# A change to a kernel

A Trainium2 kernel in raw Bass. Each change is traced through the code before it is run; then its result is given, and at the end why.

## The inputs

From the reference program:

~~~python
kernel_name = 'mk_adj_ffn_d1_adj_r2_8df035'
_drawn_inputs = setup_inputs
def setup_inputs(seed: int=0):
    np.random.seed(seed)
    _w = jnp.asarray
    def _rec_inputs():
        import jax
        import jax.numpy as jnp
        _gk = jax.random.key(seed)
        x = 4.136e-05 + 0.9999 * jax.random.normal(jax.random.fold_in(_gk, 1), (4096, 256), jnp.float32)
        _a = jax.random.bernoulli(jax.random.fold_in(_gk, 2), 0.000488281, (4096, 4096))
        _a = jnp.logical_or(_a, jnp.swapaxes(_a, -1, -2))
        _a = jnp.logical_or(_a, jnp.eye(4096, dtype=bool))
        _af = _a.astype(jnp.float32)
        adj = _af
        return (x, adj)
    x, adj = _rec_inputs()
    def _L0_gnn_setup():
        import jax, jax.numpy as jnp
        import numpy as np
        N = 8192
        D_IN = 256
        D_OUT = 256
        AVG_DEG = 32.0
        key = jax.random.key(seed)
        k1, k2, k3, k4 = jax.random.split(key, 4)
        p = AVG_DEG / N
        adjacency = (jax.random.uniform(k1, (N, N)) < p).astype(jnp.float32)
        adjacency = jnp.maximum(adjacency, adjacency.T)
        node_degree = jnp.sum(adjacency, axis=1, keepdims=True) + 1.0
        x = jax.random.normal(k2, (N, D_IN), dtype=jnp.float32)
        W = jax.random.normal(k3, (D_IN, D_OUT), dtype=jnp.float32) * (1.0 / np.sqrt(D_IN))
        b = jax.random.normal(k4, (D_OUT,), dtype=jnp.float32) * 0.01
        return {'x': x, 'adjacency': adjacency, 'node_degree': node_degree, 'W': W, 'b': b}
    _L0_gnn_all = _L0_gnn_setup()
    _L0_gnn_in = {k: v for k, v in _L0_gnn_all.items() if k in ('W', 'b')}
    del _L0_gnn_all
    def _L0_ffn_setup():
        import jax, jax.numpy as jnp
        import numpy as np
        IN_DIM = 256
        HID = 512
        E = 16
        TOPK = 2
        key = jax.random.key(seed)
        ks = jax.random.split(key, 8)
        s = 0.02
        x = jax.random.normal(ks[0], (4, 1024, IN_DIM), dtype=jnp.float32)
        Wr = jax.random.normal(ks[1], (IN_DIM, E), dtype=jnp.float32) * s
        br = jnp.zeros((E,), dtype=jnp.float32)
        W1 = jax.random.normal(ks[2], (E, IN_DIM, HID), dtype=jnp.float32) * s
        b1 = jnp.zeros((E, HID), dtype=jnp.float32)
        W2 = jax.random.normal(ks[3], (E, HID, IN_DIM), dtype=jnp.float32) * s
        b2 = jnp.zeros((E, IN_DIM), dtype=jnp.float32)
        return {'x': x, 'Wr': Wr, 'br': br, 'W1': W1, 'b1': b1, 'W2': W2, 'b2': b2}
    _L0_ffn_all = _L0_ffn_setup()
    _L0_ffn_in = {k: v for k, v in _L0_ffn_all.items() if k in ('Wr', 'br', 'W1', 'b1', 'W2', 'b2')}
    del _L0_ffn_all
    return {'x': x, 'adj': adj, 'L0_gnn_W': _L0_gnn_in['W'], 'L0_gnn_b': _L0_gnn_in['b'], 'L0_ffn_Wr': _L0_ffn_in['Wr'], 'L0_ffn_br': _L0_ffn_in['br'], 'L0_ffn_W1': _L0_ffn_in['W1'], 'L0_ffn_b1': _L0_ffn_in['b1'], 'L0_ffn_W2': _L0_ffn_in['W2'], 'L0_ffn_b2': _L0_ffn_in['b2']}
def setup_inputs(seed=0):
    import zlib
    import numpy as np
    out = dict(_drawn_inputs(seed))
    spreads = {'L0_ffn_br': (0.0, 0.287), 'L0_ffn_b1': (0.0, 0.8), 'L0_ffn_b2': (0.0, 0.272)}
    factors = {'L0_gnn_b': 8.0}
    for name, (base, spread) in spreads.items():
        noise = np.random.default_rng([zlib.crc32(name.encode()), seed]).standard_normal(out[name].shape)
        drawn = base * np.exp(spread * noise) if base else spread * noise
        out[name] = jnp.asarray(drawn.astype(out[name].dtype))
    for name, factor in factors.items():
        out[name] = (out[name] * factor).astype(out[name].dtype)
    return out
~~~

## The kernel

This version passes the check below. Parts that the changes do not touch are left out, as marked.

~~~python
from contextlib import ExitStack
import numpy as np
import concourse.bass as bass
from concourse import mybir
ALU = mybir.AluOpType
ACT = mybir.ActivationFunctionType
AX_X = mybir.AxisListType.X
F32 = mybir.dt.float32
F16 = mybir.dt.float16
I32 = mybir.dt.int32
U32 = mybir.dt.uint32
P = 128
N = 4096
D = 256
E = 16
H = 512
TOPK = 2
T = N // P
DC = D // P
HC = H // P
CH = 4
CW = N // CH
JC = CW // P
G = 2 * CH
XC = CH
XT = T // XC
HW = D + 2
EPS = 1e-5
CAP = N
BLOCKS = N * TOPK // P + E - 1
U = 8
ROUNDS = (BLOCKS + U - 1) // U
SPARE = ROUNDS * U - N * TOPK // P
PLACES = E * CAP + SPARE * P
LW = 16
SX = 2.0 ** 11
SW = 2.0 ** 8
SH = 2.0 ** 6
def build(nc, x, adj, gnn_W, gnn_b, Wr, br, W1, b1, W2, b2, out):
    ctx = ExitStack()
    def sb(name, shape, dt):
        return ctx.enter_context(nc.sbuf_tensor(name, shape, dt))
    def sem(name):
        return ctx.enter_context(nc.semaphore(name))
    feats = nc.dram_tensor("feats", (N + P, 2 * D), F32, kind="Internal").ap()
    lists = nc.dram_tensor("lists", (PLACES, LW), I32, kind="Internal").ap()
    results = nc.dram_tensor("results", (TOPK * N + P, D), F32, kind="Internal").ap()
    w1h = sb("w1h", [P, E * DC * H], F16)
    w1l = sb("w1l", [P, E * DC * H], F16)
    w2h = sb("w2h", [P, E * HC * D], F16)
# ... lines 51 to 70 stand in the diff
    wg = sb("wg", [P, DC, D], F32)
    gb = sb("gb", [P, D], F32)
# ... lines 73 to 78 stand in the diff
    ones16 = sb("ones16", [P, P], F16)
    iota_e = sb("iota_e", [P, E], F32)
    iota_p = sb("iota_p", [P, 1], F32)
    thr = sb("thr", [P, T], F32)
    mhalf = sb("mhalf", [P, XT], F32)
    zrow = hl[:, :, :].rearrange("p a b -> p (a b)").bitcast(F32)
    mean = sb("mean", [P, T], F32)
    rstd = sb("rstd", [P, T], F32)
# ... lines 87 to 92 stand in the diff
    eT = sb("eT", [P, D], F32)
    x1, xf = pooled, xs
    pay = sb("pay", [P, 2 * D], F16)
    base = sb("base", [P, 2, D], F32)
# ... lines 97 to 106 left out
    i8 = sb("i8", [P, 8], U32)
    sc = sb("sc", [P, 8], F32)
# ... lines 109 to 116 stand in the diff
    posf = sb("posf", [P, 2], F32)
    posi = sb("posi", [P, 2], I32)
    tok = sb("tok", [P, TOPK, 2], F32)
    tok_step = sb("tok_step", [P, TOPK, 2], F32)
    place = sb("place", [P, 2, LW], I32)
    cnt = sb("cnt", [P, E], F32)
# ... lines 123 to 137 stand in the diff
    q_o = banks[6:8]
    S = {}
    def ev(name):
        if name not in S:
            S[name] = sem(name)
        return S[name]
    def after(eng, name, t):
# ... lines 145 to 156 stand in the diff
    def landed4(eng, sems, q, r):
        eng.wait_ge(sems[r % 4], (q * (U // 4) + r // 4 + 1) * 16)
    def landed(eng, sems, q, r):
        eng.wait_ge(sems[r], (q + 1) * 16)
    FC = N // P // 4
    y_v = results[0:TOPK * N, :].rearrange("(p k j) d -> p k (j d)", p=P, k=FC)
    out_v = out.rearrange("(p k j) d -> p k (j d)", p=P, k=FC)
    ybuf = [w2h[:, :].bitcast(F32)[:, k * 8 * D:(k + 1) * 8 * D] for k in range(4)]
    obuf = [w2l[:, :].bitcast(F32)[:, k * 4 * D:(k + 1) * 4 * D] for k in range(4)]
    x_v = x.rearrange("(n p) d -> p n d", p=P)
    consts = [(wg[:, :, :], gnn_W.rearrange("(c p) n -> p c n", p=P)),
              (wr[:, :, :], Wr.rearrange("(c p) n -> p c n", p=P)),
              (b2s[:, :], b2),
              (gb[:, :], gnn_b.rearrange("(a d) -> a d", a=1).broadcast_to([P, D])),
              (brb[:, :], br.rearrange("(a d) -> a d", a=1).broadcast_to([P, E]))]
# ... lines 172 to 181 left out
    def is_(t, cond):
        return cond(t) if isinstance(t, int) else True
    def over_blocks(eng, step):
        for r in range(U):
            step(0, r)
# ... lines 187 to 193 stand in the diff
    def exists(q, r):
        return not isinstance(q, int) or 0 <= U * q + r < BLOCKS
    def blk(q, r):
        return q * U + r
# ... lines 198 to 261 stand in the diff
        with sp.Fori(1, ROUNDS - 1) as q:
            for r in range(U):
                load_list(q, r)
        for r in range(BLOCKS - U * (ROUNDS - 1)):
            load_list(ROUNDS - 1, r)
# ... lines 267 to 281 stand in the diff
    def _(pe):
        def transposes(t, c):
            pe.wait_ge(ev("cast"), t * CH + c + 1)
# ... lines 285 to 302 left out
        def logits(s):
            after(pe, "xf_T_copied", s)
            if is_(s, lambda s: s >= 1):
                after(pe, "run_counted", s - 1)
            for c in range(DC):
# ... lines 308 to 322 stand in the diff
            has_s = is_(s, lambda s: 0 <= s < T)
            has_r = is_(r, lambda r: 0 <= r < T)
            for g in range(G):
                c, half = divmod(g, 2)
                if has_t and not half:
# ... lines 328 to 330 left out
                        transposes(t2, c2)
# ... lines 332 to 338 stand in the diff
                        both = [lambda: pe.matmul(ps_acc[odd][:, 0:D + 1], w, xh[:, j, 0:D + 1],
# ... lines 340 to 351 left out
                if g == 3 and has_s:
# ... lines 353 to 360 stand in the diff
        transposes(0, 0)
        transposes(0, 1)
# ... lines 363 to 380 stand in the diff
                low = xgT[:, r % 2, D + c * P:D + (c + 1) * P]
# ... lines 382 to 387 left out
        def hidden_T(q, r):
            after(pe, "gelued", blk(q, r))
            if not isinstance(q, int) or blk(q, r) >= 2:
                after(pe, "low_cut", blk(q, r) - 2)
            for c in range(HC):
                mm = pe.transpose(q_g[r % 2][:, c * P:(c + 1) * P], hg[r % 2][:, c * P:(c + 1) * P], id32[:, :])
            mm.then_inc(ev("hidden_T"), 1)
        def expert_out(q, r):
            after(pe, "low_cut", blk(q, r))
# ... lines 397 to 426 stand in the diff
        def cast(t, c):
            landed(act, a_in, t, c)
            if is_(t, lambda t: t * CH + c >= 2):
                act.wait_ge(ev("transposed"), t * CH + c - 1)
            act.activation(a16[:, c % 2, :], abuf[:, c * CW:(c + 1) * CW], ACT.Copy).then_inc(ev("cast"), 1)
# ... lines 432 to 446 left out
        def high_part(s):
# ... lines 448 to 450 left out
            act.activation(pay[:, 0:D], xf[:, :], ACT.Copy).then_inc(ev("high_made"), 1)
        def exps(s):
# ... lines 453 to 473 stand in the diff
            has_r = is_(r, lambda r: 0 <= r < T)
            for g in range(G):
                if g == 0 and has_r:
                    copy_xf_T(r)
                if g % 2 == 0:
                    t2, c2 = step_up(t, g // 2, 3)
                    if is_(t2, lambda t2: t2 < T):
                        cast(t2, c2)
                if g == 1 and has_r:
                    exps(r)
# ... lines 484 to 494 stand in the diff
            step(i * 2, 0, i)
# ... lines 496 to 498 left out
        def gelu(q, r):
            after(act, "biased", blk(q, r))
            if not isinstance(q, int) or blk(q, r) >= 2:
                after(act, "hidden_T", blk(q, r) - 2)
            act.activation(hg[r % 2], hb[r % 2], ACT.Gelu).then_inc(ev("gelued"), 1)
        def cut_high(q, r):
            after(act, "hidden_T", blk(q, r))
            if not isinstance(q, int) or blk(q, r) >= 2:
                after(act, "expert_out", blk(q, r) - 2)
# ... lines 508 to 517 stand in the diff
        V = dve
        def tile_of(c):
            return (xin if c < 2 else xin2), (c % 2) * XT
        def stats(c):
# ... lines 522 to 529 left out
            V.tensor_tensor(mean[:, c * XT:(c + 1) * XT], m_e, m_o, ALU.add).then_inc(ev("mean_sum"), 1)
# ... lines 531 to 536 stand in the diff
            V.tensor_tensor(dif8[:, :], dif8[:, :], dif8[:, :], ALU.mult).then_inc(ev("dif2"), 1)
            after(V, "dif2", c)
            after(V, "var_sum", c)
            V.scalar_tensor_tensor(out=var8[:, c, :], in0=dif8[:, :], scalar=D / 4.0, in1=var8[:, c, :],
                                   op0=ALU.mult, op1=ALU.add).then_inc(ev("var_made"), 1)
            after(V, "var_made", c)
            V.tensor_scalar(var8[:, c, :], var8[:, c, :], 1.0 / D, EPS, ALU.mult, ALU.add)\
# ... lines 544 to 557 stand in the diff
            V.wait_ge(ev("transposed"), t * CH + c + 1)
# ... lines 559 to 571 stand in the diff
                after(V, "xf_T", s - 1)
# ... lines 573 to 601 left out
        def norm_x1(s, odd):
            after(V, "x1_rstd", s)
            V.tensor_scalar(xf[:, :], x1[:, :], mv[:, 0:1], vr[:, 1:2], ALU.subtract, ALU.mult)\
             .then_inc(ev("xf_made"), 1)
            after(V, "xf_made", s)
            if is_(s, lambda s: s >= 2):
                V.wait_ge(ev("base_out"), (s - 1) * 16)
            V.scalar_tensor_tensor(out=base[:, odd, :], in0=xf[:, :], scalar=1.0 / SX, in1=x1[:, :],
                                   op0=ALU.mult, op1=ALU.add).then_inc(ev("residual_made"), 1)
        def top1(s):
            after(V, "logits", s)
            V.scalar_tensor_tensor(out=lg[:, :], in0=ps_S[:, 0:E], scalar=1.0 / SX, in1=brb[:, :],
                                   op0=ALU.mult, op1=ALU.add).then_inc(ev("lg_made"), 1)
# ... lines 615 to 618 left out
        def top2(s):
# ... lines 620 to 635 left out
            V.tensor_scalar(sc[:, 5:7], p8[:, 0:2], sc[:, 4:5], None, ALU.mult).then_inc(ev("top_w"), 1)
            after(V, "top_if", s)
            V.tensor_scalar(oh[:, 0, :], iota_e[:, :], i2[:, 0:1], None, ALU.is_equal).then_inc(ev("hot0"), 1)
            V.tensor_scalar(oh[:, 1, :], iota_e[:, :], i2[:, 1:2], None, ALU.is_equal).then_inc(ev("hot1"), 1)
# ... lines 640 to 650 stand in the diff
            after(V, "place_base", s)
            V.tensor_tensor(run[:, :], ps_S[:, 2 * E:3 * E], run[:, :], ALU.add).then_inc(ev("run_counted"), 1)
# ... lines 653 to 663 left out
            after(V, "place1", s)
# ... lines 665 to 675 stand in the diff
            s, r = t - 1, t - 2
            has_s = is_(s, lambda s: 0 <= s < T)
            has_r = is_(r, lambda r: 0 <= r < T)
            for g in range(G):
                if g % 2 == 0:
                    t2, c2 = step_up(t, g // 2, 1)
                    if is_(t2, lambda t2: t2 < T and (t2, c2) != (0, 1)):
                        copy_chunk(t2, c2)
                if g == 0 and has_s:
                    pool_x(s, 1 - odd)
                if g == 1 and has_r:
                    top1(r)
                if g == 2 and has_r:
                    top2(r)
                if g == 4 and has_s:
                    graph_add(s, 1 - odd)
                if g == 5 and has_r:
# ... lines 693 to 700 stand in the diff
                               op0=ALU.mult, op1=ALU.add).then_inc(ev("table_step"), 1)
        V.wait_ge(ev("table_step"), 1)
        V.wait_ge(ev("w_cut"), T)
        V.tensor_tensor(over, cnt[:, :].unsqueeze(2).broadcast_to([P, E, T]),
                        thr[:, :].unsqueeze(1).broadcast_to([P, E, T]), ALU.is_gt).then_inc(ev("table_step"), 1)
# ... lines 706 to 713 stand in the diff
        V.wait_ge(ev("table_step"), 5)
        V.tensor_scalar(cum[:, :], cum[:, :], iota_p[:, 0:1], None, ALU.is_le).then_inc(ev("table_step"), 1)
        V.wait_ge(ev("table_step"), 6)
        V.tensor_reduce(tbl[:, 0:1], cum[:, :], AX_X, ALU.add).then_inc(ev("table_step"), 1)
# ... lines 718 to 734 stand in the diff
            if not isinstance(q, int) or blk(q, r) >= 2:
# ... lines 736 to 742 stand in the diff
            V.scalar_tensor_tensor(out=hb[r % 2], in0=q_h[r % 2][:, :], scalar=1.0 / (SX * SW),
                                   in1=b1all[:, bass.ds(e * H, H)],
                                   op0=ALU.mult, op1=ALU.add).then_inc(ev("biased"), 1)
        def cut_low(q, r):
            after(V, "high_cut", blk(q, r))
            V.scalar_tensor_tensor(out=hl[:, r % 2, :], in0=q_g[r % 2][:, :], scalar=SH, in1=hh[:, r % 2, :],
                                   op0=ALU.mult, op1=ALU.subtract).then_inc(ev("low_cut"), 1)
        def weigh(q, r):
            after(V, "expert_out", blk(q, r))
# ... lines 752 to 770 stand in the diff
            if k >= 4:
# ... lines 772 to 776 left out
    def _(pool):
        L = pool
# ... lines 779 to 781 left out
        L.affine_select(out=id32[:, :], in_=id32[:, :], compare_op=ALU.not_equal, fill=1.0, base=0,
                        pattern=[[-1, P]], channel_multiplier=1).then_inc(ev("p_id32"), 1)
        L.wait_ge(ev("p_id32"), 2)
        L.tensor_copy(id16[:, :], id32[:, :]).then_inc(ev("constants"), 1)
        L.wait_ge(ev("p_ones16"), 1)
        L.affine_select(out=before[:, :], in_=ones16[:, :], compare_op=ALU.is_gt, fill=0.0, base=0,
                        pattern=[[1, P]], channel_multiplier=-1).then_inc(ev("constants"), 1)
# ... lines 789 to 798 left out
        L.iota(run[:, :], [[CAP, E]], base=0, channel_multiplier=0, allow_small_or_imprecise_dtypes=True)\
         .then_inc(ev("constants"), 1)
        L.iota(thr[:, :], [[P, T]], base=0, channel_multiplier=0, allow_small_or_imprecise_dtypes=True)\
# ... lines 802 to 837 stand in the diff
            n = DC * H
# ... lines 839 to 848 left out
        def list_tokens(s):
# ... lines 850 to 853 left out
            for k in range(TOPK):
                L.indirect_dma_start(lists, bass.IndirectOffsetOnAxis(ap=posi[:, k:k + 1].bitcast(U32), axis=0),
                                     place[:, k, :], None).then_inc(ev("listed"), 16)
        def store_base(s, odd):
            after(L, "base_made", s)
            L.dma_start(feats[bass.ds(s * P, P), D:2 * D], base[:, odd, :]).then_inc(ev("base_out"), 16)
        def step(t, odd, e):
            s, r = t - 1, t - 2
            if is_(t, lambda t: t < T):
                cut_weights(t, odd, e)
            if is_(s, lambda s: 0 <= s < T):
                rstd1(s)
            if is_(r, lambda r: 0 <= r < T):
                list_tokens(r)
            if is_(s, lambda s: 0 <= s < T):
                store_feats(s)
            if is_(r, lambda r: 0 <= r < T):
# ... lines 871 to 911 stand in the diff
_OUTS = [((N, D), 'float32')]
# ... lines 913 to 930 left out
~~~

## The check

Each version is built for the chip and then run in the instruction-level simulator with its race detector on. The run must end, and the outputs must be finite and agree with the reference within bounds. A version can fail by a data race, a semaphore race, a deadlock, NaN or inf, wrong values, a read of memory that it has not written, or a refusal by the build. The simulator fills memory that was never written with NaN and refuses most reads of bytes that still belong to an earlier tile.

## Change 1, to the kernel above

~~~diff
--- before.py
+++ after.py
@@ -51,20 +51,19 @@
     w2l = sb("w2l", [P, E * HC * D], F16)
     xin = w2h[:, :].bitcast(F32).rearrange("p (n d) -> p n d", d=D)
     xin2 = w2l[:, :].bitcast(F32).rearrange("p (n d) -> p n d", d=D)
-    pads = w1l[:, :].bitcast(I32).rearrange("p (q w) -> p q w", w=LW)
-    pads2 = w1h[:, 0:SPARE * LW * 2].bitcast(I32).rearrange("p (q w) -> p q w", w=LW)
+    pads = w1l[:, (E * DC * H - 2 * P * LW):].bitcast(I32).rearrange("p (q w) -> p q w", w=LW)
     xparts = sb("xparts", [P, T * (HW + D)], F16)
     xh = xparts[:, 0:T * HW].rearrange("p (n w) -> p n w", w=HW)
     xl = xparts[:, T * HW:T * (HW + D)].rearrange("p (n w) -> p n w", w=D)
     b1all = xparts[:, 0:2 * E * H].bitcast(F32)
     abuf = sb("abuf", [P, CH * CW], F32)
-    xg = [abuf[:, k * 2 * D:(k + 1) * 2 * D] for k in range(4)]
+    xg = [abuf[:, k * 2 * D:(k + 1) * 2 * D] for k in range(U)]
     xg16 = [g[:, 0:D].bitcast(F16) for g in xg]
-    hb = [abuf[:, 8 * D + k * H:8 * D + (k + 1) * H] for k in range(2)]
-    hg = [abuf[:, 12 * D + k * H:12 * D + (k + 1) * H] for k in range(2)]
     a16 = sb("a16", [P, 2, CW], F16)
     at = sb("at", [P, 2, CW], F16)
     wst = sb("wst", [P, DC * H], F32)
+    hb = [a16[:, k, :].bitcast(F32) for k in range(2)]
+    hg = [wst[:, k * H:(k + 1) * H] for k in range(2)]
     xgT, hh = at[:, :, 0:2 * D], at[:, :, 2 * D:2 * D + H]
     hl = sb("hl", [P, 2, H], F16)
     info = sb("info", [P, U, 3], I32)
@@ -73,6 +72,9 @@
     wr = sb("wr", [P, DC, E], F32)
     brb = sb("brb", [P, E], F32)
     b2s = sb("b2s", [E, D], F32)
+    b2l = sb("b2l", [E, D], F16)
+    b2hl = sb("b2hl", [2 * E, D], F16)
+    sel = sb("sel", [2 * E, E], F16)
     id32 = sb("id32", [P, P], F32)
     id16 = sb("id16", [P, P], F16)
     before = sb("before", [P, P], F16)
@@ -87,6 +89,8 @@
     st6 = sb("st6", [P, XC, XT, 6], F32)
     var8 = sb("var8", [P, XC, XT], F32)
     dif8 = sb("dif8", [P, XT], F32)
+    minus = sb("minus", [P, T], F32)
+    shift0 = sb("shift0", [P, T], F32)
     xt = sb("xt", [P, 2, D], F32)
     xs = sb("xs", [P, D], F32)
     pooled = sb("pooled", [P, D], F32)
@@ -109,8 +113,6 @@
     i2 = sb("i2", [P, 2], F32)
     oh = sb("oh", [P, 2, E], F32)
     msk = sb("msk", [P, E], F16)
-    cmb = sb("cmb", [P, E], F32)
-    cT = sb("cT", [E, P], F32)
     run = sb("run", [P, E], F32)
     posb = sb("posb", [P, E], F32)
     junk = sb("junk", [P, 2, E], F32)
@@ -123,15 +125,14 @@
     nblk = sb("nblk", [P, E], F32)
     cum = sb("cum", [P, E], F32)
     tbl = sb("tbl", [P, 8], F32)
-    tabi = sb("tabi", [P, 2], I32)
-    tab = wst[0:1, E * T + E * E:E * T + E * E + 2 * P].bitcast(I32)
+    tab = pay[0:1, :].bitcast(I32)
     over = wst[:, 0:E * T].rearrange("p (e m) -> p e m", m=T)
-    tri = wst[:, E * T:E * T + E * E].rearrange("p (e f) -> p e f", f=E)
+    tri = st6.rearrange("p c k s -> p (c k s)").bitcast(F16)[:, 0:E * E].rearrange("p (e f) -> p e f", f=E)
     tmp3 = wst[:, 0:E * E].rearrange("p (e f) -> p e f", f=E)
     banks = [ctx.enter_context(nc.psum_tensor(f"bank{i}", [P, 512], F32)) for i in range(8)]
     ps_tp = [b[:, :].bitcast(F16) for b in banks[0:2]]
     ps_acc = banks[2:4]
-    ps_T, ps_Z, ps_S, ps_B = banks[4:8]
+    ps_T, ps_Z, ps_S, ps_R = banks[4:8]
     q_x = [b[:, :].bitcast(F16) for b in banks[0:2]]
     q_h = banks[2:4]
     q_g = banks[4:6]
@@ -145,12 +146,12 @@
         eng.wait_ge(ev(name), t + 1)
     def passed(eng):
         eng.sem_inc(ev("passed"), 1)
-    CONSTANTS = 16
+    CONSTANTS = 12
     x_in = [sem(f"x_in{c}") for c in range(XC)]
     a_in = [sem(f"a_in{c}") for c in range(CH)]
     xt_in = [sem(f"xt_in{c}") for c in range(2)]
     lst_in = [sem(f"lst_in{c}") for c in range(U)]
-    xg_in = [sem(f"xg_in{c}") for c in range(4)]
+    xg_in = [sem(f"xg_in{c}") for c in range(U)]
     stored = [sem(f"stored{c}") for c in range(4)]
     y_in = [sem(f"y_in{c}") for c in range(4)]
     y_out = [sem(f"y_out{c}") for c in range(4)]
@@ -187,7 +188,7 @@
         with eng.Fori(1, ROUNDS - 1) as q:
             for r in range(U):
                 step(q, r)
-        for r in range(BLOCKS + 1 - U * (ROUNDS - 1)):
+        for r in range(BLOCKS + 2 - U * (ROUNDS - 1)):
             step(ROUNDS - 1, r)
     def shift(q, r, k):
         return q + (r + k) // U, (r + k) % U
@@ -198,64 +199,56 @@
     block = ctx.enter_context(nc.Block())
     @block.sync
     def _(sp):
+        def load_x(c):
+            sp.dma_start(xin[:, c * XT:(c + 1) * XT, :] if c < 2 else xin2[:, (c - 2) * XT:(c - 1) * XT, :],
+                         x_v[:, c * XT:(c + 1) * XT, :]).then_inc(x_in[c], 16)
+        def load_adj0(c):
+            sp.dma_start(abuf[:, c * CW:(c + 1) * CW], adj[0:P, c * CW:(c + 1) * CW]).then_inc(a_in[c], 16)
+        load_x(0)
+        load_adj0(0)
+        load_x(1)
+        load_x(2)
+        load_adj0(1)
+        load_x(3)
         for dst, src in consts[0:2]:
             sp.dma_start(dst, src).then_inc(ev("consts_in"), 16)
-        for c in range(XC):
-            sp.dma_start(xin[:, c * XT:(c + 1) * XT, :] if c < 2 else xin2[:, (c - 2) * XT:(c - 1) * XT, :],
-                         x_v[:, c * XT:(c + 1) * XT, :]).then_inc(x_in[c], 16)
-            sp.dma_start(abuf[:, c * CW:(c + 1) * CW], adj[0:P, c * CW:(c + 1) * CW]).then_inc(a_in[c], 16)
+        load_adj0(2)
+        load_adj0(3)
         for dst, src in consts[2:]:
             sp.dma_start(dst, src).then_inc(ev("consts_in"), 16)
         def load_adj(t, c):
             sp.wait_ge(ev("cast"), t * CH - CH + c + 1)
             sp.dma_start(abuf[:, c * CW:(c + 1) * CW],
                          adj[bass.ds(t * P, P), c * CW:(c + 1) * CW]).then_inc(a_in[c], 16)
-        def load_weights(t, odd):
+        def load_weights(t, odd, e):
             if is_(t, lambda t: t > 0):
                 after(sp, "w_cut", t - 1)
-            if odd:
-                e = t // 2
-                sp.dma_start(wst[:, :].rearrange("p (c n) -> p c n", c=HC),
-                             W2[bass.ds(e, 1), :, :].rearrange("a (c p) n -> p (a c) n", p=P)).then_inc(ev("w_in"), 16)
-            else:
-                e = t // 2
-                sp.dma_start(wst[:, :].rearrange("p (c n) -> p c n", c=DC),
-                             W1[bass.ds(e, 1), :, :].rearrange("a (c p) n -> p (a c) n", p=P)).then_inc(ev("w_in"), 16)
-        def step(t, odd):
-            if is_(t, lambda t: t >= T):
-                return
+            W, c = ((W1, DC), (W2, HC))[odd]
+            sp.dma_start(wst[:, :].rearrange("p (c n) -> p c n", c=c),
+                         W[bass.ds(e, 1), :, :].rearrange("a (c p) n -> p (a c) n", p=P)).then_inc(ev("w_in"), 16)
+        def step(t, odd, e):
             if is_(t, lambda t: t > 0):
                 for c in range(CH):
                     load_adj(t, c)
             if is_(t, lambda t: t >= 2):
                 after(sp, "x1_made", t - 2)
             sp.dma_start(xt[:, odd, :], x[bass.ds(t * P, P), :]).then_inc(xt_in[odd], 16)
-            load_weights(t, odd)
-        def step_i(t, odd):
-            step(t, odd)
+            load_weights(t, odd, e)
         for t in (0, 1):
-            step_i(t, t)
+            step(t, t, 0)
         with sp.Fori(1, T // 2) as i:
-            for odd in (0, 1):
-                t = i * 2 + odd
-                for c in range(CH):
-                    load_adj(t, c)
-                after(sp, "x1_made", t - 2)
-                sp.dma_start(xt[:, odd, :], x[bass.ds(t * P, P), :]).then_inc(xt_in[odd], 16)
-                after(sp, "w_cut", t - 1)
-                W, c = ((W1, DC), (W2, HC))[odd]
-                sp.dma_start(wst[:, :].rearrange("p (c n) -> p c n", c=c),
-                             W[bass.ds(i, 1), :, :].rearrange("a (c p) n -> p (a c) n", p=P)).then_inc(ev("w_in"), 16)
+            step(i * 2, 0, i)
+            step(i * 2 + 1, 1, i)
+        sp.wait_ge(ev("b2_cut"), 1)
+        sp.dma_start(b2hl[E:2 * E, :], b2l[:, :]).then_inc(ev("b2_in"), 16)
         sp.wait_ge(ev("multiplied"), T * CH)
         sp.dma_start(b1all, b1.rearrange("(a e) h -> a (e h)", a=1).broadcast_to([P, E * H])).then_inc(ev("b1_in"), 16)
         sp.wait_ge(ev("table_made"), 1)
-        sp.dma_start(tab[0:1, :], tabi[:, :]).then_inc(ev("table_in"), 16)
-        sp.wait_ge(ev("table_in"), 16)
         sp.wait_ge(ev("listed"), 16 * 2 * T)
         def load_list(q, r):
             if not isinstance(q, int) or q > 0:
                 landed4(sp, stored, q - 1, r)
-            row = sp.value_load(tab[0:1, bass.ds(blk(q, r) * 2, 1)], min_val=0, max_val=PLACES - P)
+            row = sp.value_load(tab[0:1, bass.ds(blk(q, r), 1)], min_val=0, max_val=PLACES - P)
             sp.dma_start(info[:, r, :], lists[bass.ds(row, P), 0:3]).then_inc(lst_in[r], 16)
         for r in range(U):
             load_list(0, r)
@@ -267,15 +260,15 @@
         for n in range(BLOCKS - 4, BLOCKS):
             landed4(sp, stored, *divmod(n, U))
         after(sp, "expert_out", BLOCKS - 1)
+        def load_results(k):
+            sp.dma_start(ybuf[k % 4], y_v[:, k, :]).then_inc(y_in[k % 4], 16)
+        for k in range(4):
+            load_results(k)
         for k in range(FC):
-            if k >= 4:
-                after(sp, "summed", k - 4)
-            sp.dma_start(ybuf[k % 4], y_v[:, k, :]).then_inc(y_in[k % 4], 16)
-            if k >= 1:
-                after(sp, "summed", k - 1)
-                sp.dma_start(out_v[:, k - 1, :], obuf[(k - 1) % 4]).then_inc(y_out[(k - 1) % 4], 16)
-        after(sp, "summed", FC - 1)
-        sp.dma_start(out_v[:, FC - 1, :], obuf[(FC - 1) % 4]).then_inc(y_out[(FC - 1) % 4], 16)
+            after(sp, "summed", k)
+            sp.dma_start(out_v[:, k, :], obuf[k % 4]).then_inc(y_out[k % 4], 16)
+            if k + 4 < FC:
+                load_results(k + 4)
         for k in range(4):
             sp.wait_ge(y_out[k], 16 * (FC // 4))
     @block.tensor
@@ -308,15 +301,10 @@
                 mm = pe.matmul(ps_S[:, 0:E], eT[:, c * P:(c + 1) * P], wr[:, c, :], start=c == 0, stop=c == DC - 1)
             mm.then_inc(ev("logits"), 1)
         def rank(s):
-            after(pe, "combine_made", s)
+            after(pe, "mask_made", s)
             pe.matmul(ps_S[:, E:2 * E], before[:, :], msk[:, :], start=True, stop=True)
-            pe.matmul(ps_S[:, 2 * E:3 * E], ones16[:, :], msk[:, :], start=True, stop=True)
-            if is_(s, lambda s: s >= 1):
-                after(pe, "base_made", s - 1)
-            pe.transpose(ps_B[0:E, D:D + P], cmb[:, :], id32[:, :]).then_inc(ev("ranked"), 1)
-        def bias2(s):
-            after(pe, "combine_T_copied", s)
-            pe.matmul(ps_B[:, 0:D], cT[:, :], b2s[:, :], start=True, stop=True).then_inc(ev("bias2"), 1)
+            pe.matmul(ps_S[:, 2 * E:3 * E], ones16[:, :], msk[:, :], start=True, stop=True)\
+              .then_inc(ev("ranked"), 1)
         def step(t, odd):
             s, r = t - 1, t - 2
             has_t = is_(t, lambda t: t < T)
@@ -332,7 +320,7 @@
                     if c == 0 and is_(t, lambda t: t >= 2):
                         after(pe, "acc_read", t - 2)
                     if isinstance(t, int) and t == 0:
-                        after(pe, "xparts_made", c)
+                        after(pe, f"x_cut{c}", 0)
                 if has_t:
                     for j in range(g * JC // 2, (g + 1) * JC // 2):
                         w = at[:, c % 2, (j % JC) * P:(j % JC + 1) * P]
@@ -353,8 +341,6 @@
                     graph_out(s)
                 if g == 4 and has_r:
                     rank(r)
-                if g == 6 and has_r:
-                    bias2(r)
                 if g == 7 and has_s:
                     xf_T(s)
         pe.wait_ge(ev("constants"), CONSTANTS)
@@ -363,18 +349,18 @@
         pe.wait_ge(ev("consts_in"), 16 * len(consts))
         over_tiles(pe, step)
         def tokens_T(q, r):
-            landed4(pe, xg_in, q, r)
+            landed(pe, xg_in, q, r)
             if not isinstance(q, int) or blk(q, r) >= 2:
                 after(pe, "tokens_T_copied", blk(q, r) - 2)
             for c in range(2 * DC):
-                mm = pe.transpose(q_x[r % 2][:, c * P:(c + 1) * P], xg16[r % 4][:, c * P:(c + 1) * P], id16[:, :])
+                mm = pe.transpose(q_x[r % 2][:, c * P:(c + 1) * P], xg16[r][:, c * P:(c + 1) * P], id16[:, :])
             mm.then_inc(ev("tokens_T"), 1)
         def hidden(q, r):
             after(pe, "tokens_T_copied", blk(q, r))
             if not isinstance(q, int) or blk(q, r) >= 2:
                 after(pe, "biased", blk(q, r) - 2)
             passed(pe)
-            e = pe.value_load(tab[0:1, bass.ds(blk(q, r) * 2 + 1, 1)], min_val=0, max_val=E - 1)
+            e = pe.value_load(tab[0:1, bass.ds(blk(q, r) + P, 1)], min_val=0, max_val=E - 1)
             n = 0
             for c in range(DC):
                 high = xgT[:, r % 2, c * P:(c + 1) * P]
@@ -397,30 +383,35 @@
             if not isinstance(q, int) or blk(q, r) >= 2:
                 after(pe, "weighted", blk(q, r) - 2)
             passed(pe)
-            e = pe.value_load(tab[0:1, bass.ds(blk(q, r) * 2 + 1, 1)], min_val=0, max_val=E - 1)
+            e = pe.value_load(tab[0:1, bass.ds(blk(q, r) + P, 1)], min_val=0, max_val=E - 1)
             n = 0
+            pe.matmul(q_o[r % 2][:, 0:D], sel[:, bass.ds(e, 1)].broadcast_to([2 * E, P]), b2hl[:, :], start=True, stop=False)
             for c in range(HC):
                 high, low = hh[:, r % 2, c * P:(c + 1) * P], hl[:, r % 2, c * P:(c + 1) * P]
                 wh = w2h[:, bass.ds(e * (HC * D) + c * D, D)]
                 wl = w2l[:, bass.ds(e * (HC * D) + c * D, D)]
                 for a, w in ((high, wh), (high, wl), (low, wh)):
-                    mm = pe.matmul(q_o[r % 2][:, 0:D], a, w, start=n == 0, stop=n == 3 * HC - 1)
+                    mm = pe.matmul(q_o[r % 2][:, 0:D], a, w, start=False, stop=n == 3 * HC - 1)
                     n += 1
             mm.then_inc(ev("expert_out"), 1)
-        pe.wait_ge(ev("table_in"), 16)
-        after(pe, "base_made", T - 1)
-        after(pe, "run_counted", T - 1)
+        pe.wait_ge(ev("table_step"), 11)
+        for k in range(2):
+            mm = pe.matmul(ps_R[0:1, k * P:(k + 1) * P], tbl[:, 3 + k:4 + k], id32[:, :], start=True, stop=True)
+        mm.then_inc(ev("table_T"), 1)
+        pe.wait_ge(ev("table_made"), 1)
+        pe.wait_ge(ev("b2_in"), 16)
+        pe.wait_ge(ev("sel_made"), 3)
         tokens_T(0, 0)
         def bstep(q, r):
-            prev, nxt = shift(q, r, -1), shift(q, r, 1)
-            if exists(*prev):
-                hidden_T(*prev)
+            prev, prev2, nxt = shift(q, r, -1), shift(q, r, -2), shift(q, r, 1)
             if exists(q, r):
                 hidden(q, r)
             if exists(*nxt):
                 tokens_T(*nxt)
             if exists(*prev):
-                expert_out(*prev)
+                hidden_T(*prev)
+            if exists(*prev2):
+                expert_out(*prev2)
         over_blocks(pe, bstep)
     @block.scalar
     def _(act):
@@ -453,21 +444,28 @@
             after(act, "max_made", s)
             act.activation(ex[:, :], lg[:, :], ACT.Exp, bias=sc[:, 0:1], accum_out=sc[:, 1:2])\
                .then_inc(ev("exps_made"), 1)
-        def copy_combine_T(s):
-            after(act, "ranked", s)
-            if is_(s, lambda s: s >= 1):
-                after(act, "bias2", s - 1)
-            act.activation(cT[:, :], ps_B[0:E, D:D + P], ACT.Copy, scale=0.5).then_inc(ev("combine_T_copied"), 1)
+        def halve_base(s, odd):
+            after(act, "residual_made", s)
+            act.activation(base[:, odd, :], base[:, odd, :], ACT.Copy, scale=0.5).then_inc(ev("base_made"), 1)
+        def scale_x(c):
+            src = (xin if c < 2 else xin2)[:, (c % 2) * XT:(c % 2 + 1) * XT, :]
+            after(act, "x_shift", c)
+            for k in range(XT):
+                n = c * XT + k
+                last = act.activation(src[:, k, :], src[:, k, :], ACT.Identity, scale=rstd[:, n:n + 1],
+                                      bias=shift0[:, n:n + 1])
+            last.then_inc(ev("x_scaled"), 1)
+            after(act, "x_scaled", c)
+            act.activation(xh[:, c * XT:(c + 1) * XT, 0:D], src, ACT.Copy).then_inc(ev("xh_made"), 1)
         cast(0, 0)
+        scale_x(0)
         cast(0, 1)
-        for c in range(XC):
-            after(act, "x_scaled", c)
-            src = (xin if c < 2 else xin2)[:, (c % 2) * XT:(c % 2 + 1) * XT, :]
-            act.activation(xh[:, c * XT:(c + 1) * XT, 0:D], src, ACT.Copy).then_inc(ev("xh_made"), 1)
-            if c == 0:
-                cast(0, 2)
-        act.wait_ge(ev("lists_filled"), 32)
-        act.wait_ge(ev("xparts_made"), XC)
+        scale_x(1)
+        cast(0, 2)
+        scale_x(2)
+        scale_x(3)
+        act.wait_ge(ev("consts_in"), 16 * len(consts))
+        act.activation(b2hl[0:E, :], b2s[:, :], ACT.Copy, scale=SW).then_inc(ev("b2_high"), 1)
         def step(t, odd, e):
             s, r = t - 1, t - 2
             has_s = is_(s, lambda s: 0 <= s < T)
@@ -484,11 +482,13 @@
                 if g == 2 and has_s:
                     copy_pooled_T(s)
                 if g == 3 and is_(t, lambda t: t < T):
+                    if isinstance(t, int) and t == 1:
+                        for c in range(XC):
+                            after(act, f"x_cut{c}", 0)
                     cut_weights(t, odd, e)
-                if g == 5 and has_r:
-                    copy_combine_T(r)
                 if g == 7 and has_s:
                     high_part(s)
+                    halve_base(s, 1 - odd)
         for t in (0, 1):
             step(t, t, 0)
         with act.Fori(1, T // 2 - 1) as i:
@@ -508,10 +508,10 @@
             act.activation(hh[:, r % 2, :], q_g[r % 2][:, :], ACT.Copy, scale=SH).then_inc(ev("high_cut"), 1)
         def bstep(q, r):
             prev = shift(q, r, -1)
+            if exists(q, r):
+                gelu(q, r)
             if exists(*prev):
                 cut_high(*prev)
-            if exists(q, r):
-                gelu(q, r)
         over_blocks(act, bstep)
     @block.vector
     def _(dve):
@@ -531,6 +531,9 @@
             V.tensor_tensor(dif8[:, :], m_e, m_o, ALU.subtract).then_inc(ev("dif"), 1)
             V.tensor_tensor(var8[:, c, :], v_e, v_o, ALU.add).then_inc(ev("var_sum"), 1)
             after(V, "mean_sum", c)
+            V.tensor_scalar(minus[:, c * XT:(c + 1) * XT], mean[:, c * XT:(c + 1) * XT], -0.5, None, ALU.mult)\
+             .then_inc(ev("minus_made"), 1)
+            after(V, "minus_made", c)
             V.tensor_scalar(mean[:, c * XT:(c + 1) * XT], mean[:, c * XT:(c + 1) * XT], 0.5, None, ALU.mult)\
              .then_inc(ev("mean_made"), 1)
             after(V, "dif", c)
@@ -544,14 +547,11 @@
              .then_inc(ev("var_eps"), 1)
             after(V, "var_eps", c)
             V.tensor_scalar(var8[:, c, :], var8[:, c, :], SX ** -2, None, ALU.mult).then_inc(ev("var_ready"), 1)
-        def scale_x(c):
-            src, k0 = tile_of(c)
-            after(V, "rstd_made", c)
-            after(V, "mean_made", c)
-            for k in range(XT):
-                last = V.tensor_scalar(src[:, k + k0, :], src[:, k + k0, :], mean[:, c * XT + k:c * XT + k + 1],
-                                       rstd[:, c * XT + k:c * XT + k + 1], ALU.subtract, ALU.mult)
-            last.then_inc(ev("x_scaled"), 1)
+        def low_x(eng, c):
+            after(eng, "xh_made", c)
+            src = (xin if c < 2 else xin2)[:, (c % 2) * XT:(c % 2 + 1) * XT, :]
+            eng.tensor_tensor(xl[:, c * XT:(c + 1) * XT, :], src, xh[:, c * XT:(c + 1) * XT, 0:D], ALU.subtract)\
+               .then_inc(ev(f"x_cut{c}"), 1)
         V.memset(zrow, 0.0).then_inc(ev("zeros_made"), 1)
         V.memset(xh[:, :, D:D + 2], 1.0).then_inc(ev("ones_made"), 1)
         def copy_chunk(t, c):
@@ -559,13 +559,15 @@
             if is_(t, lambda t: t * CH + c >= 2):
                 V.wait_ge(ev("multiplied"), t * CH + c - 1)
             V.tensor_copy(at[:, c % 2, :], ps_tp[c % 2]).then_inc(ev("at_made"), 1)
-        stats(0)
-        copy_chunk(0, 0)
         for c in range(XC):
-            if c + 1 < XC:
-                stats(c + 1)
-            scale_x(c)
-        copy_chunk(0, 1)
+            stats(c)
+            if c < 2:
+                copy_chunk(0, c)
+        low_x(V, 1)
+        low_x(V, 3)
+        after(V, "b2_high", 0)
+        V.scalar_tensor_tensor(out=b2l[:, :], in0=b2s[:, :], scalar=SW, in1=b2hl[0:E, :],
+                               op0=ALU.mult, op1=ALU.subtract).then_inc(ev("b2_cut"), 1)
         def pool_x(s, odd):
             V.wait_ge(xt_in[odd], s // 2 * 16 + 16 if isinstance(s, int) else (s - odd) * 8 + 16)
             if is_(s, lambda s: s >= 1):
@@ -640,11 +642,6 @@
             after(V, "hot1", s)
             after(V, "hot0", s)
             V.tensor_tensor(msk[:, :], oh[:, 0, :], oh[:, 1, :], ALU.add).then_inc(ev("mask_made"), 1)
-            after(V, "top_w", s)
-            V.tensor_scalar(cmb[:, :], oh[:, 0, :], sc[:, 5:6], None, ALU.mult).then_inc(ev("combine0"), 1)
-            after(V, "combine0", s)
-            V.scalar_tensor_tensor(out=cmb[:, :], in0=oh[:, 1, :], scalar=sc[:, 6:7], in1=cmb[:, :],
-                                   op0=ALU.mult, op1=ALU.add).then_inc(ev("combine_made"), 1)
         def places(s):
             after(V, "ranked", s)
             V.tensor_tensor(posb[:, :], ps_S[:, E:2 * E], run[:, :], ALU.add).then_inc(ev("place_base"), 1)
@@ -665,11 +662,6 @@
             V.tensor_copy(posi[:, :], posf[:, :]).then_inc(ev("placed"), 1)
             after(V, "rows_put", s)
             V.tensor_tensor(tok[:, :, :], tok[:, :, :], tok_step[:, :, :], ALU.add).then_inc(ev("token_next"), 1)
-        def finish_base(s, odd):
-            after(V, "bias2", s)
-            after(V, "residual_made", s)
-            V.scalar_tensor_tensor(out=base[:, odd, :], in0=base[:, odd, :], scalar=0.5, in1=ps_B[:, 0:D],
-                                   op0=ALU.mult, op1=ALU.add).then_inc(ev("base_made"), 1)
         V.wait_ge(ev("constants"), CONSTANTS)
         V.wait_ge(ev("consts_in"), 16 * len(consts))
         def step(t, odd):
@@ -693,8 +685,6 @@
                     places(r)
                 if g == 6 and has_s:
                     norm_x1(s, 1 - odd)
-                if g == 7 and has_r:
-                    finish_base(r, odd)
         over_tiles(V, step)
         after(V, "run_counted", T - 1)
         V.scalar_tensor_tensor(out=cnt[:, :], in0=iota_e[:, :], scalar=-float(CAP), in1=run[:, :],
@@ -706,8 +696,8 @@
         V.wait_ge(ev("table_step"), 2)
         V.tensor_reduce(nblk[:, :], over, AX_X, ALU.add).then_inc(ev("table_step"), 1)
         V.wait_ge(ev("table_step"), 3)
-        V.wait_ge(ev("tri_made"), 1)
-        V.tensor_tensor(tmp3, tri[:, :, :], nblk[:, :].unsqueeze(1).broadcast_to([P, E, E]), ALU.mult)\
+        after(V, "tri_made", 0)
+        V.tensor_tensor(tmp3, tri, nblk[:, :].unsqueeze(1).broadcast_to([P, E, E]), ALU.mult)\
          .then_inc(ev("table_step"), 1)
         V.wait_ge(ev("table_step"), 4)
         V.tensor_reduce(cum[:, :], tmp3, AX_X, ALU.add).then_inc(ev("table_step"), 1)
@@ -718,17 +708,16 @@
         V.tensor_tensor_reduce(out=junk[:, 0, :], in0=cum[:, :], in1=nblk[:, :], scale=1.0, scalar=0.0,
                                op0=ALU.mult, op1=ALU.add, accum_out=tbl[:, 1:2]).then_inc(ev("table_step"), 1)
         V.wait_ge(ev("table_step"), 8)
+        V.tensor_scalar(tbl[:, 4:5], tbl[:, 0:1], float(E - 1), None, ALU.min).then_inc(ev("table_step"), 1)
         V.tensor_scalar(tbl[:, 2:3], iota_p[:, 0:1], tbl[:, 1:2], float(P), ALU.subtract, ALU.mult)\
          .then_inc(ev("table_step"), 1)
-        V.wait_ge(ev("table_step"), 9)
-        V.wait_ge(ev("table_step"), 7)
+        V.wait_ge(ev("table_step"), 10)
         V.scalar_tensor_tensor(out=tbl[:, 3:4], in0=tbl[:, 0:1], scalar=float(CAP), in1=tbl[:, 2:3],
                                op0=ALU.mult, op1=ALU.add).then_inc(ev("table_step"), 1)
-        V.tensor_scalar(tabi[:, 1:2], tbl[:, 0:1], float(E - 1), None, ALU.min).then_inc(ev("table_step"), 1)
-        V.wait_ge(ev("table_step"), 10)
-        V.wait_ge(ev("table_step"), 11)
-        V.tensor_copy(tabi[:, 0:1], tbl[:, 3:4]).then_inc(ev("table_made"), 1)
-        V.wait_ge(ev("table_in"), 16)
+        after(V, "table_T", 0)
+        V.wait_ge(ev("feats_out"), 16 * T)
+        V.tensor_copy(tab[:, :], ps_R[0:1, 0:2 * P]).then_inc(ev("table_made"), 1)
+        after(V, "table_made", 0)
         V.wait_ge(ev("b1_in"), 16)
         def copy_tokens_T(q, r):
             after(V, "tokens_T", blk(q, r))
@@ -736,7 +725,7 @@
                 after(V, "hidden", blk(q, r) - 2)
             V.tensor_copy(xgT[:, r % 2, :], q_x[r % 2][:, 0:2 * D]).then_inc(ev("tokens_T_copied"), 1)
         def bias1(q, r):
-            e = V.value_load(tab[0:1, bass.ds(blk(q, r) * 2 + 1, 1)], min_val=0, max_val=E - 1)
+            e = V.value_load(tab[0:1, bass.ds(blk(q, r) + P, 1)], min_val=0, max_val=E - 1)
             after(V, "hidden", blk(q, r))
             if not isinstance(q, int) or blk(q, r) >= 2:
                 after(V, "gelued", blk(q, r) - 2)
@@ -752,19 +741,19 @@
             if not isinstance(q, int) or blk(q, r) >= 4:
                 landed4(V, stored, *shift(q, r, -4))
             V.scalar_tensor_tensor(out=orow[r % 4], in0=q_o[r % 2][:, 0:D], scalar=info[:, r, 2:3].bitcast(F32),
-                                   in1=xg[r % 4][:, D:2 * D], op0=ALU.mult, op1=ALU.add)\
+                                   in1=xg[r][:, D:2 * D], op0=ALU.mult, op1=ALU.add)\
              .then_inc(ev("weighted"), 1)
         copy_tokens_T(0, 0)
         def bstep(q, r):
-            prev, nxt = shift(q, r, -1), shift(q, r, 1)
-            if exists(*prev):
-                cut_low(*prev)
+            prev, prev2, nxt = shift(q, r, -1), shift(q, r, -2), shift(q, r, 1)
             if exists(q, r):
                 bias1(q, r)
             if exists(*nxt):
                 copy_tokens_T(*nxt)
             if exists(*prev):
-                weigh(*prev)
+                cut_low(*prev)
+            if exists(*prev2):
+                weigh(*prev2)
         over_blocks(V, bstep)
         for k in range(FC):
             landed(V, y_in, k // 4, k % 4)
@@ -802,36 +791,48 @@
          .then_inc(ev("constants"), 1)
         L.memset(mhalf[:, :], -0.5).then_inc(ev("constants"), 1)
         L.memset(place[:, :, :], 0).then_inc(ev("constants"), 1)
-        Q = E * CAP // P
-        L.memset(pads[:, :, :], 0).then_inc(ev("pads_zero"), 1)
-        L.memset(pads2[:, :, :], 0).then_inc(ev("pads_zero"), 1)
-        L.wait_ge(ev("pads_zero"), 2)
+        L.memset(sel[:, :], 0.0).then_inc(ev("sel_made"), 1)
+        for k in range(2):
+            L.wait_ge(ev("sel_made"), 1 + k)
+            L.affine_select(out=sel[:, :], in_=sel[:, :], compare_op=ALU.not_equal, fill=SH, base=-E * k,
+                            pattern=[[-1, E]], channel_multiplier=1).then_inc(ev("sel_made"), 1)
+        L.memset(pads, 0).then_inc(ev("pads_zero"), 1)
+        after(L, "pads_zero", 0)
         for w, first in ((0, N), (1, TOPK * N)):
-            L.iota(pads[:, :, w], [[0, Q // P], [1, P]], base=first, channel_multiplier=0).then_inc(ev("constants"), 1)
-            L.iota(pads2[:, :, w], [[0, SPARE]], base=first, channel_multiplier=1).then_inc(ev("constants"), 1)
+            L.iota(pads[:, :, w], [[1, P]], base=first, channel_multiplier=0).then_inc(ev("pads_made"), 1)
         def rstd0(c):
             after(L, "var_ready", c)
-            L.tensor_tensor(rstd[:, c * XT:(c + 1) * XT], var8[:, c, :], mhalf[:, :], ALU.pow)\
-             .then_inc(ev("rstd_made"), 1)
+            cols = slice(c * XT, (c + 1) * XT)
+            L.tensor_tensor(rstd[:, cols], var8[:, c, :], mhalf[:, :], ALU.pow).then_inc(ev("rstd_made"), 1)
+            after(L, "rstd_made", c)
+            after(L, "minus_made", c)
+            L.tensor_tensor(shift0[:, cols], minus[:, cols], rstd[:, cols], ALU.mult).then_inc(ev("x_shift"), 1)
         def low0(c):
             after(L, "xh_made", c)
             src = (xin if c < 2 else xin2)[:, (c % 2) * XT:(c % 2 + 1) * XT, :]
             L.tensor_tensor(xl[:, c * XT:(c + 1) * XT, :], src, xh[:, c * XT:(c + 1) * XT, 0:D], ALU.subtract)\
-             .then_inc(ev("xparts_made"), 1)
+             .then_inc(ev(f"x_cut{c}"), 1)
         rstd0(0)
-        for c in range(XC):
-            if c + 1 < XC:
-                rstd0(c + 1)
-            low0(c)
-        L.wait_ge(ev("constants"), CONSTANTS)
-        L.dma_start(lists[0:E * CAP, :].rearrange("(p q) w -> p q w", q=Q), pads).then_inc(ev("lists_filled"), 16)
-        L.dma_start(lists[E * CAP:PLACES, :].rearrange("(q p) w -> p q w", p=P), pads2)\
+        rstd0(1)
+        low0(0)
+        rstd0(2)
+        rstd0(3)
+        low0(2)
+        L.wait_ge(ev("pads_made"), 2)
+        L.dma_start(lists[0:E * CAP, :].rearrange("(a p q) w -> p a q w", p=P, q=P),
+                    pads.unsqueeze(1).broadcast_to([P, E * CAP // P // P, P, LW])).then_inc(ev("lists_filled"), 16)
+        L.dma_start(lists[E * CAP:PLACES, :].rearrange("(p q) w -> p q w", q=P), pads[0:SPARE, :, :])\
          .then_inc(ev("lists_filled"), 16)
         L.wait_ge(ev("zeros_made"), 1)
         L.dma_start(feats[N:N + P, :], zrow).then_inc(ev("spare_rows"), 16)
-        L.wait_ge(ev("lists_filled"), 32)
+        L.wait_ge(ev("constants"), CONSTANTS)
         L.wait_ge(ev("ones_made"), 1)
-        L.wait_ge(ev("xparts_made"), XC)
+        L.memset(tri, 1.0).then_inc(ev("tri_ones"), 1)
+        after(L, "tri_ones", 0)
+        L.affine_select(out=tri, in_=tri, compare_op=ALU.is_ge, fill=0.0, base=0,
+                        pattern=[[1, E], [-1, E]], channel_multiplier=0).then_inc(ev("tri_made"), 1)
+        for c in range(XC):
+            after(L, f"x_cut{c}", 0)
         def cut_weights(t, odd, e):
             after(L, "w_scaled", t)
             high, low = ((w1h, w1l), (w2h, w2l))[odd]
@@ -871,41 +872,37 @@
                 store_base(r, odd)
         for t in (0, 1):
             step(t, t, 0)
+        L.wait_ge(ev("lists_filled"), 32)
         with L.Fori(1, T // 2 - 1) as i:
             step(i * 2, 0, i)
             step(i * 2 + 1, 1, i)
         for t in range(T - 2, T + 2):
             step(t, t % 2, t // 2)
-        L.wait_ge(ev("w_cut"), T)
-        L.memset(tri, 1.0).then_inc(ev("p_tri"), 1)
-        L.wait_ge(ev("p_tri"), 1)
-        L.affine_select(out=tri, in_=tri, compare_op=ALU.is_ge, fill=0.0, base=0,
-                        pattern=[[1, E], [-1, E]], channel_multiplier=0).then_inc(ev("tri_made"), 1)
         L.wait_ge(ev("feats_out"), 16 * T)
         L.wait_ge(ev("base_out"), 16 * T)
         L.wait_ge(ev("spare_rows"), 16)
         def gather(q, r):
             landed(L, lst_in, q, r)
-            if not isinstance(q, int) or blk(q, r) >= 4:
-                after(L, "weighted", blk(q, r) - 4)
+            if not isinstance(q, int) or q > 0:
+                after(L, "weighted", blk(q - 1, r))
             passed(L)
-            L.indirect_dma_start(xg[r % 4], None, feats,
+            L.indirect_dma_start(xg[r], None, feats,
                                  bass.IndirectOffsetOnAxis(ap=info[:, r, 0:1].bitcast(U32), axis=0))\
-             .then_inc(xg_in[r % 4], 16)
+             .then_inc(xg_in[r], 16)
         def store_results(q, r):
             after(L, "weighted", blk(q, r))
             passed(L)
             L.indirect_dma_start(results, bass.IndirectOffsetOnAxis(ap=info[:, r, 1:2].bitcast(U32), axis=0),
                                  orow[r % 4], None, bounds_check=TOPK * N - 1, oob_is_err=False)\
              .then_inc(stored[r % 4], 16)
-        for r in range(2):
+        for r in range(3):
             gather(0, r)
         def bstep(q, r):
-            nxt, prev = shift(q, r, 2), shift(q, r, -1)
+            nxt, prev2 = shift(q, r, 3), shift(q, r, -2)
             if exists(*nxt):
                 gather(*nxt)
-            if exists(*prev):
-                store_results(*prev)
+            if exists(*prev2):
+                store_results(*prev2)
         over_blocks(L, bstep)
     ctx.close()
 _INS = ['x', 'adj', 'L0_gnn_W', 'L0_gnn_b', 'L0_ffn_Wr', 'L0_ffn_br', 'L0_ffn_W1', 'L0_ffn_b1', 'L0_ffn_W2', 'L0_ffn_b2']
~~~

### Trace

1. Hunks in order.
- Buffers: `pads` becomes the last 4096 fp16 of `w1l`, `pads2` goes, `xg` has 8 slots of `abuf`, `hb` lies in `a16`, `hg` in `wst`.
- New `b2l`, `b2hl`, `sel`, `minus`, `shift0`; `cmb`, `cT`, `tabi` go.
- `tab` lies in `pay`, `tri` in `st6`; bank 7 becomes `ps_R`. `CONSTANTS` 12, `xg_in` U semaphores, `over_blocks` one more trip.
- SP: new load order, one `step`, the `b2hl` DMA, no table DMA, new tail.
- PE: `rank` without the transpose, no `bias2`, the table by matmul, the bias in `expert_out`, a two-deep lag.
- ACT: `scale_x`, `halve_base`, gelu before cut_high. DVE: `low_x`, `minus`, no combine or `finish_base`. Pool: `sel`, pads, `shift0`, earlier `tri`, gathers three ahead.

2. Does SBUF still hold? Weights 131072, `xparts` 32896, `abuf` 16384, `a16`/`at`/`wst` 12288, `hl` 2048, `info` 96, `wg` 2048, `gb` 1024, `wr` and `brb` 192, `b2s` 1024: 199072. New b2 and `sel` tiles 1056, identity, `before` and `ones16` 1280, iotas to `rstd` 484, `st6` to `shift0` 1184, `xt` to `base` 8192: 211268. Small tiles 888: 212156. The Trainium skill gives about 208 KiB, about 212,800, which leaves about 650 bytes for lines 97 to 106. Those lines are left out; growth is 728 bytes. `orow` cannot be four fresh 1 KiB rows there, so it aliases something unseen; `xt` and `base` would fit it. This stays a small doubt.

3. Pads. 4096 fp16 are 2048 int32 = 128*16, so `pads` is [128,128,16]. E*CAP = 65536 = 4*128*128, so a = 4 and each row gets N + row%128, as the old patterns gave. SPARE is 80-64 = 16; `pads[0:SPARE]` fills 2048 rows alike. Pad bytes begin at element 12288, expert 12, cut at t = 24; Pool waits `lists_filled` 32 before its Fori. The first `list_tokens` comes at t = 2, inside it. ACT's removed wait protected `pads2` in `w1h`, which is gone. Four iotas leave `constants`, so 16-4 = 12.

4. Prologue: can it lock? V runs stats(0), copy_chunk(0,0), stats(1), copy_chunk(0,1), stats(2), stats(3), low_x(1), low_x(3). ACT runs cast(0,0), scale_x(0), cast(0,1), scale_x(1), cast(0,2), scale_x(2), scale_x(3). copy_chunk(0,1) needs cast(0,1), which needs `x_shift` 1, which needs stats(0) and Pool's rstd0(0). Pool's rstd0(2) sits behind low0(0), which needs only scale_x(0). V's wait on `b2_high` needs ACT after scale_x(3), which needs rstd0(3) only. No cycle.

5. Values and order there. `minus` = -0.5*sum is read from `mean` before its in-place halving, fenced by `minus_made`. x*rstd + shift0 equals the old (x-mean)*rstd. In-place writes follow all reads of stats(c), since `x_shift` follows `var_ready` and `minus_made`. The eight activations carry one increment on the last; the skill calls the ACT queue strict FIFO, and `x_scaled` is awaited. PE at t = 0 waits `x_cut{c}`, and chunk c covers tiles 8c to 8c+7, the same eight. ACT first overwrites `xin` (`w2h`) at t = 1 and waits all four `x_cut` first; Pool waits them before any cut.

6. `tri` over `st6`: 192 fp32 are 384 fp16, at least 256. Is every stats read finished? Pool passed rstd0(3), hence `var_ready` 4 and `minus_made` 4; mean_sum, dif and var_sum all precede these. That ends the reads. `st6.rearrange` is called on the tensor itself, a form the library shows for tensors.

7. Removed combine work. `rank` waits `mask_made`, and V's `ranked` wait protects `msk`. The `top_w` wait goes with it: who reads `sc[:, 5:7]` next? Those lines are left out. V still waits `hot0` and `hot1`, which are issued after `top_w` on the same FIFO, so any later reader comes behind its completion.

8. `base`: `halve_base(s)` waits `residual_made`; `store_base(r, odd)` waits `base_made`; parities agree (s = t-1 uses 1-odd, r uses odd). norm_x1 at s waits `(s - 1) * 16`, the stores through s-2. ACT waits at g 7 for V's g 6, whose own inputs need casts ACT issued earlier. No cycle.

9. b2: `sel` puts 64 at rows e and E+e (base -16 for k = 1). The product is SH*(high+low) of b2*SW. `q_o` carries SH from `hh`; the W2 scale line is left out, while W1's is SW by `1.0 / (SX * SW)`. With W2 likewise, the bias scale fits and the weights then apply once per choice, giving the old sum. The bias matmul has start=True, the rest start=False, one group per bank. The step-0 stationary lies in the column-step range the skill lists. `b2hl` rows: ACT, then V, then SP's DMA, then PE on `b2_in` 16. V reads `b2s` behind ACT's full `consts_in` wait.

10. Table: `table_step` runs 8 at `tbl1`, 9 and 10 for columns 4 and 2, 11 for column 3; PE waits 11. Matmul of a [128,1] column by `id32` gives [1,128] rows, multiples of 128 or small integers. The second start clears bits, not data. V waits `table_T` and all `feats_out` before writing `pay`; SP, PE and V wait `table_made`. Indices blk and blk+128 match columns 3 and 4. PE writes bank 7 again, and bank 6 after the dropped `run_counted` wait, only past `table_made`, which V issues after reading both.

11. Aliases in the block phase: `xg` 8*512 = 4096 fp32 fills `abuf`; casts end before `multiplied` 128, which SP awaited before any list load. `hb` is 512 fp32 per half of `a16`; V waited the last `transposed`. `hg` fills `wst`; its first write follows `biased`, after V's table reads.

12. Lagged loop, step n. PE: hidden(n), tokens_T(n+1), hidden_T(n-1), expert_out(n-2). V: bias1(n), copy(n+1), cut_low(n-1), weigh(n-2). ACT: gelu(n), cut_high(n-1). expert_out(n-2) needs cut_low(n-2) of V step n-1, which needs cut_high of ACT step n-1, which needs hidden_T(n-2) of PE step n-1. Acyclic. Parity reuse: `q_g` waits low_cut n-3, `hh` waits expert_out n-3, `hl` follows that through `high_cut`.

13. Gathers: first reuse is gather(1,0) at Pool (0,5), waiting weighted block 0, made at V step 2, which needs block 3's gather from Pool step 0. In general gather n+3 waits weighted n-5. List b needs store b-8, issued at Pool step b-6, before gather b at b-3. Middle trip q = 4, r = 0: prev2 = (3,6). Last: 81-72 = 9 trips; r = 8 gives prev2 = 78 alone, so block 78 is weighed and stored. At (0,0), prev2 is -2, rejected.

14. Tail: load k+4 follows `summed` k, and stores wait it too; four loads precede, after the last expert_out.

15. Forecast: no fault found. The riskiest new access is `tab` written over `pay`, closed by `V.wait_ge(ev("feats_out"), 16 * T)`; leftover doubt sits with `orow`'s unseen home and the tight space. A pass is expected.

Verdict before the run: it passes the check (chance of passing: 82 in 100).

### Result

The version failed with a semaphore race.

~~~text
SemaphoreRace: Pool (I-6031) increments semaphore 235:base_out from 16 to 32 and is not ordered after DVE (I-4820)'s wait for it >= 16, which can be met by Pool (I-5995) (incremented it to 16) and also by this update: on hardware the wait may pass after either.
~~~

## Trying a fix

Pool I-6031 is the store of tile 1 (16 to 32), I-5995 that of tile 0, and DVE I-4820 the wait in `norm_x1(2)`: `(s - 1) * 16` is 16. Before the change, `finish_base(1)` made `base_made` on DVE at g 7, after that wait at g 6, so store 1 followed it. Now `halve_base(1)` makes `base_made` on ACT one step earlier, so store 1 can precede the wait. Nothing orders two DMAs, so increments of store 1 may fill the count while store 0 still reads `base`. Step 8 of the trace checked counts and parities only. While both slots of `base` share the semaphore `base_out`, store s must follow the wait or the increments it counts. Awaiting them in `store_base` covers every tile, the last included, and adds no semaphore. The per-slot DMA semaphores printed keep such an order.

~~~diff
--- before.py
+++ after.py
@@ -858,4 +858,6 @@
         def store_base(s, odd):
             after(L, "base_made", s)
+            if is_(s, lambda s: s >= 1):
+                L.wait_ge(ev("base_out"), s * 16)
             L.dma_start(feats[bass.ds(s * P, P), D:2 * D], base[:, odd, :]).then_inc(ev("base_out"), 16)
         def step(t, odd, e):
~~~

Store s now starts only at `base_out` s * 16, so it is ordered after every increment that `norm_x1(s + 1)` counts. Store s + 1 follows `residual_made` of tile s + 1, hence that wait. In the loop the first s is 0, a wait for 0, which holds at once. Pool waits only for its own issued DMAs, so no cycle arises, and no space is added. The block phase may still hide a second fault. Chance of passing: 80 in 100.

The patched version passed the check.

The run confirms the cause and the patch (the patched version was not run on a chip); it does not test another place. The patch cures the fault and gives up the overlap of two `base` stores. Untested: a wait in `store_base` for `residual_made` of tile s + 1, except at the last tile. "Step 8 of the trace checked counts and parities only" is false: it also says "No cycle." "Nothing orders two DMAs" is too broad: within one ring a later write follows an earlier read; across engines nothing is ordered, so the count can still fill early. `store_feats(2)`, which stands before store 1 on Pool, is left out; that it does not order store 1 after the wait is taken from the message.

## Why change 1 failed

An increment that a wait for at least a count did not count is safe if ordered after that wait, or after the increments it counted. That is the rule of the race check. DVE program order, `finish_base` behind `norm_x1`, gave the first kind; the added wait gives the second.

A chip could store wrong values (not run): the Trainium skill's DMA page says two DMAs in flight on one semaphore can fill the count early.

The trace in hindsight. Step 8 went wrong. It quoted `(s - 1) * 16`, read it as "the stores through s-2", checked parity and cycles, and stopped. It assumed that no other store could supply the count. Asking what holds store 1 back from DVE's wait at s = 2 would have led to `after(L, "base_made", s)` and then to the new engine behind it. Step 15 named the `tab` write as the riskiest access and passed over this one. Step 7 weighed the waits removed with the combine work, but not the ordering that the removed `finish_base` gave; the patched version puts an order back on Pool.

To carry over. When a change moves or removes what a DMA is ordered behind, such as the producer of the "made" semaphore it waits for, recheck each wait on that DMA's semaphore: ask whether every increment that the wait does not count is still ordered after the wait, or after the increments which it counts; if neither, add an order that supplies one.
